# Two transformer layers with attention, gated feed-forward and mixture of experts

A Trainium2 kernel in raw Bass, and a series of changes to it. Each change is traced through the code, then its result is given.

Each attention layer loops over 16 key-value heads, and each head is a turn of `n` steps in which every engine runs its own program and meets the others only through counting semaphores. At a step the tensor engine forms causal scores, VectorE adds the bias and takes the row extreme, and ScalarE exponentiates one step behind. `LAG` steps later the probabilities are transposed in chunks through the two banks `core.TP` and split into a rounded part `PH` (ScalarE) and a remainder `PL` (VectorE). Groups of four query tiles are then multiplied by the values in `core.O`, copied to `o_sb`, projected, scaled by reciprocal row sums and added into `core.x`. Meanwhile the next query and key projections pass through `core.PJ`, with GpSimd computing low-order parts; `at(i, per_turn, count)` turns a count within a head into a running semaphore value.

## The inputs

The reference program's inputs, by name, type and shape:

~~~text
L0_attn_inputs: float32 [2, 1024, 128]
L0_attn_W_qkv: float32 [128, 4096]
L0_attn_W_out: float32 [2048, 128]
L0_ffn_w_gate: int32 [384, 128]
L0_ffn_w_up: int32 [384, 128]
L0_ffn_w_down: int32 [128, 384]
L1_attn_Wq: float32 [128, 1024]
L1_attn_Wk: float32 [128, 1024]
L1_attn_Wv: float32 [128, 1024]
L1_attn_Wo: float32 [1024, 128]
L1_attn_bo: float32 [128]
L1_ffn_gate_w: float32 [8, 128]
L1_ffn_w1: float32 [8, 128, 128]
L1_ffn_b1: float32 [8, 128]
L1_ffn_w2: float32 [8, 128, 128]
L1_ffn_b2: float32 [8, 128]
~~~

## The kernel

This version passes the check below. Parts that the changes do not touch are left out, as marked.

~~~python
import numpy as np
import concourse.bass as bass
from concourse import mybir
from contextlib import ExitStack
F32 = mybir.dt.float32
F32R = mybir.dt.float32r
I32 = mybir.dt.int32
ALU = mybir.AluOpType
ACT = mybir.ActivationFunctionType
AX = mybir.AxisListType
P = 128
C = 128
BATCH = 2
SEQ = 1024
TOK = BATCH * SEQ
NT = TOK // P
QT = SEQ // P
D = 64
KVH = 16
FH = 384
E = 8
LAG = 3
CAP = int(1.25 * TOK / E)
EPS = 1e-5
MASKED = -1e34
LANES = 4
def alibi_slopes(n):
    base = 2.0 ** (-2.0 ** (-(np.log2(n) - 3)))
    return (base ** np.arange(1, n + 1, dtype=np.float32)).astype(np.float32)
class Core:
    def __init__(self, nc, ctx):
        self.nc = nc
        def sb(name, shape, dt=F32):
            return ctx.enter_context(nc.sbuf_tensor(name, shape, dt))
        def ps(name, cols):
            return ctx.enter_context(nc.psum_tensor(name, [P, cols], F32))
# ... lines 37 to 44 left out
def wait_apart(eng, sem, value, passed):
    wait(eng, sem, value)
    if not isinstance(value, int):
        eng.sem_inc(passed, 1)
def wait(eng, sem, value):
    if isinstance(value, int) and value <= 0:
        return
    eng.wait_ge(sem, value)
class Norm:
    def __init__(self, core, ctx, name, exact):
        nc = core.nc
        self.core, self.exact = core, exact
        def sb(n, shape, dt=F32):
            return ctx.enter_context(nc.sbuf_tensor(f"{name}_{n}", shape, dt))
        def sem(n):
            return ctx.enter_context(nc.semaphore(f"{name}_{n}"))
# ... lines 61 to 76 left out
    STEPS = NT // LANES
    def vector(self, dve, hi=None, lo=None):
        nc, x = self.core.nc, self.core.x
        n = [0]
        def then(ins):
            n[0] += 1
            ins.then_inc(self.dve_done, 1)
            dve.wait_ge(self.dve_done, n[0])
        def wide(ap):
            return ap.unsqueeze(2).broadcast_to([P, LANES, C])
# ... lines 87 to 105 left out
        if not self.exact:
            for g in range(self.STEPS):
                cols = slice(g * 512, (g + 1) * 512)
                dve.wait_ge(self.rounded, g + 1)
                nc.vector.tensor_tensor(lo[:, cols], self.core.TP[g % 2][:], hi[:, cols].bitcast(F32),
                                        ALU.subtract).then_inc(self.split, 1)
    def scalar(self, act, hi=None):
        nc = self.core.nc
        for g in range(self.STEPS):
            s = slice(g * LANES, (g + 1) * LANES)
            act.wait_ge(self.var_ready, g + 1)
            nc.scalar.activation(self.std[:, s], self.var[:, s], ACT.Sqrt).then_inc(self.std_ready, 1)
        for g in range(self.STEPS):
            act.wait_ge(self.turned, g + 1)
            out = self.xT if self.exact else hi
            nc.scalar.activation(out[:, g * 512:(g + 1) * 512], self.core.TP[g % 2][:], ACT.Copy)\
                .then_inc(self.rounded, 1)
    def tensor(self, pe):
        nc = self.core.nc
        for g in range(self.STEPS):
            pe.wait_ge(self.xn_ready, g + 1)
            if g >= 2:
                pe.wait_ge(self.rounded if self.exact else self.split, g - 1)
            for n in range(LANES):
                last = nc.tensor.transpose(self.core.TP[g % 2][:, n * P:(n + 1) * P],
                                           self.xn[:, g * LANES + n, :], self.core.ident[:])
            last.then_inc(self.turned, 1)
class Attention:
    def __init__(self, core, ctx, name, nq, w_q, w_k, w_out, slopes):
        nc = core.nc
        self.core, self.nq, self.name = core, nq, name
        self.w_q, self.w_k, self.w_out = w_q, w_k, w_out
        self.alibi = slopes is not None
        self.n = 2 * nq * QT
        self.groups = self.n // 4
        self.chunks = 12 * self.n // QT
        self.parts = 1 + nq
        self.proj = 2 * self.parts
        self.when = {2: ([0, 3, 5, 8, 11, 13], [3, 4, 7, 9, 11, 13]),
                     1: ([0, 1, 3, 5], [1, 3, 4, 5])}[nq]
        self.weights_step = self.n // 2 - 2
        def sb(n, shape, dt=F32):
            return ctx.enter_context(nc.sbuf_tensor(f"{name}_{n}", shape, dt))
        def sem(n):
            return ctx.enter_context(nc.semaphore(f"{name}_{n}"))
        self.xh = sb("xh", [P, TOK], F32R)
        self.xl = sb("xl", [P, TOK], F32R)
        self.V = sb("V", [P, NT, KVH * D])
        if self.alibi:
            self.rel = sb("rel", [P, SEQ])
            self.slopes = sb("slopes", [P, nq * KVH])
            self.slope = sb("slope", [P, nq])
        self.bias = [sb(f"bias{h}", [P, SEQ]) for h in range(nq if self.alibi else 1)]
    def loop_memory(self, ctx):
        nc, name, nq = self.core.nc, self.name, self.nq
        def sb(n, shape, dt=F32):
            return ctx.enter_context(nc.sbuf_tensor(f"{name}_{n}", shape, dt))
        def sem(n):
            return ctx.enter_context(nc.semaphore(f"{name}_{n}"))
# ... lines 165 to 205 left out
    def place(self, s):
        s %= self.n
        return s // (self.nq * QT), (s // QT) % self.nq, s % QT
    def first_chunk(self, s):
        t = s % QT
        return (s // QT) * 12 + (t if t < 4 else 4 + 2 * (t - 4))
    def score_banks(self, s):
        first = self.first_chunk(s) % 4
        return self.core.scores[:, first * 512:first * 512 + (s % QT + 1) * P]
    def scores_free(self, s):
        users = [k for k in range(s - 4, s)
                 if {c % 4 for c in range(self.first_chunk(k), self.end_chunk(k))}
                 & {c % 4 for c in range(self.first_chunk(s), self.end_chunk(s))}]
        return max(users) + 1
    def end_chunk(self, s):
        return self.first_chunk(s) + (1 if s % QT < 4 else 2)
    def at(self, i, per_turn, count):
        return i * per_turn + count
    def projections(self, s, last):
        half = self.n // 2
        phase, k = s // half, s % half
        if s >= self.n or (phase == 1 and last):
            return None
        at = self.when[phase]
        return (1 - phase, at.index(k)) if k in at else None
    def projected(self, s, last):
        half = self.n // 2
        steps = list(self.when[0]) + ([] if last else [half + k for k in self.when[1]])
        return self.proj + sum(k <= s for k in steps)
    def outputs(self, s):
        return (s - LAG - 4) // 4
    def steps(self, first, last):
        for s in range(self.n + (LAG + 5 if last else 0)):
            def live(k):
                return k < self.n and (k >= 0 or not first)
            yield s, live
    def part_of(self, b, m):
        part, cols = m // 2, slice((m % 2) * 512, (m % 2) * 512 + 512)
        return part, cols
    def sync(self, sp):
        w_q, w_k, w_out, nq = self.w_q, self.w_k, self.w_out, self.nq
        def load(j):
# ... lines 248 to 262 left out
    def gpsimd(self, pool):
        nc, n, nq = self.core.nc, self.n, self.nq
        PJ = 2 * self.proj
        def w_lo(j, before):
            wait(pool, *before)
            wait(pool, self.w_hi, j + 1)
            wait(pool, self.qk_loaded, (j + 1) * 32)
            for twice in range(2):
                last = nc.gpsimd.tensor_tensor(self.w_proj[:, :, 1, twice, :], self.raw_qk[:],
                                               self.w_proj[:, :, 0, twice, :].bitcast(F32), ALU.subtract)
            last.then_inc(self.w_lo, 1)
            return self.w_lo, j + 1
        def v_lo(j, b, count, before):
            wait(pool, *before)
            wait(pool, self.v_hi, count)
            nc.gpsimd.tensor_tensor(self.VS[b][:, :, 1, :], self.V[:, b * QT:(b + 1) * QT, bass.ds(j * D, D)],
                                    self.VS[b][:, :, 0, :].bitcast(F32), ALU.subtract).then_inc(self.v_lo, 1)
            return self.v_lo, count
        def w_o(j, freed, before):
            wait(pool, *before)
            wait(pool, self.out_loaded, (j + 1) * 32)
            wait_apart(pool, self.out_done, freed, self.pool_passed)
            nc.gpsimd.tensor_copy(self.w_o[:], self.raw_out[:]).then_inc(self.w_o_ready, 1)
            return self.w_o_ready, j + 1
        def bias(j, h, freed, count, before):
            wait(pool, *before)
            wait_apart(pool, self.maxed, freed, self.pool_passed)
            nc.gpsimd.tensor_copy(self.slope[:, h:h + 1], self.slopes[:, bass.ds(j * nq + h, 1)])\
                .then_inc(self.slope_ready, 1)
            wait_apart(pool, self.slope_ready, count, self.pool_passed)
            nc.gpsimd.tensor_tensor(self.bias[h][:], self.rel[:],
                                    self.slope[:, h:h + 1].broadcast_to([P, SEQ]), ALU.mult)\
                .then_inc(self.bias_ready, 1)
            return self.bias_ready, count
        def project_lo(b, m, event, before):
            part, cols = self.part_of(b, m)
            wait(pool, *before)
            wait(pool, self.pj_hi, event + 1)
            if part == 0:
                hi, lo, rows = self.KH[b][:, cols], self.KL[b][:, cols], slice(0, P)
            else:
                hi = lo = self.Q[b][part - 1][D:P, cols]
                rows = slice(D, P)
            nc.gpsimd.tensor_tensor(lo, self.pj_copy[m % 2][rows, :], hi.bitcast(F32), ALU.subtract)\
                .then_inc(self.pj_lo, 1)
            return self.pj_lo, event + 1
        def turn(i, last, before):
            for s in range(n):
                if pj := self.projections(s, last):
                    phase = s // (n // 2)
                    before = project_lo(*pj, self.at(i, PJ, self.proj * (1 + phase) + pj[1]), before)
                if s == 1 and nq == 2:
                    before = bias(i, 1, self.at(i, n, 0), self.at(i, nq, 2), before)
                if s == 5:
                    before = w_o(i, self.at(i, self.groups, 0), before)
                if s == 6:
                    before = v_lo(i, 1, self.at(i, 2, 2), before)
                if last:
                    continue
                if s == self.weights_step:
                    before = w_lo(i + 1, before)
                if s == n // 2 + 6:
                    before = v_lo(i + 1, 0, self.at(i, 2, 3), before)
                if self.alibi and s == n - (nq - 1) * QT + 2:
                    before = bias(i + 1, 0, self.at(i, n, n - (nq - 1) * QT), self.at(i, nq, nq + 1), before)
        before = w_lo(0, (self.w_lo, 0))
        before = v_lo(0, 0, 1, before)
        if self.alibi:
            before = bias(0, 0, 0, 1, before)
        for m in range(self.proj):
            before = project_lo(0, m, m, before)
        turn(0, False, before)
        def end_of_turn(i):
            return (self.bias_ready, self.at(i, nq, 1)) if self.alibi else (self.v_lo, self.at(i, 2, 1))
        with pool.Fori(1, KVH - 1) as i:
            turn(i, False, end_of_turn(i))
        turn(KVH - 1, True, end_of_turn(KVH - 1))
    def scalar(self, act):
        nc, n, nq = self.core.nc, self.n, self.nq
        G, CH, PJ = self.groups, self.chunks, 2 * self.proj
        def w_hi(j, freed):
            wait(act, self.qk_loaded, (j + 1) * 32)
            wait(act, self.pj_done, freed)
            for twice in range(2):
                last = nc.scalar.activation(self.w_proj[:, :, 0, twice, :], self.raw_qk[:], ACT.Copy)
            last.then_inc(self.w_hi, 1)
        def v_hi(j, b, freed):
            wait(act, self.valued, freed)
            nc.scalar.activation(self.VS[b][:, :, 0, :], self.V[:, b * QT:(b + 1) * QT, bass.ds(j * D, D)],
                                 ACT.Copy).then_inc(self.v_hi, 1)
        def project_hi(b, m, event, freed):
            part, cols = self.part_of(b, m)
            wait(act, self.pj_done, event + 1)
            wait(act, self.scored, freed)
            out = self.KH[b] if part == 0 else self.Q[b][part - 1]
            nc.scalar.activation(out[:, cols], self.core.PJ[:], ACT.Copy)
            wait(act, self.pj_lo, event - 1)
            rows = slice(0, P) if part == 0 else slice(D, P)
            nc.scalar.activation(self.pj_copy[m % 2][rows, :], self.core.PJ[rows, :], ACT.Copy).then_inc(self.pj_hi, 1)
        def round_probs(i, e, c):
            b, h, t = self.place(e)
            g = t // 4
            wait(act, self.turned, self.at(i, CH, c + 1))
            if t % 4 == 0:
                wait(act, self.valued, self.at(i, G, e // 4 - 1))
            k0 = 4 * (c - self.first_chunk(e))
            nk = min(4, t + 1 - k0)
            nc.scalar.activation(self.PH[g][:, k0:k0 + nk, (t % 4) * P:(t % 4 + 1) * P],
                                 self.core.TP[c % 2][:, 0:nk * P].rearrange("p (k q) -> p k q", q=P),
                                 ACT.Copy).then_inc(self.p_hi, 1)
        def turn(i, first, last):
            for s, live in self.steps(first, last):
                if live(s - LAG):
                    round_probs(i, s - LAG, self.first_chunk(s - LAG))
                e = s - LAG - 4
                if e % 4 == 3 and live(e):
                    q = e // 4
                    wait(act, self.valued, self.at(i, G, q + 1))
                    wait(act, self.out_done, self.at(i, G, q - 1))
                    nc.scalar.activation(self.o_sb[q % 2][:], self.core.O[:], ACT.Copy).then_inc(self.o_copied, 1)
                e = s - 1
                if live(e):
                    b, h, t = self.place(e)
                    nk = (t + 1) * P
                    wait(act, self.maxed, self.at(i, n, e + 1))
                    nc.scalar.activation(self.prob[e % 4][:, 0:nk], self.prob[e % 4][:, 0:nk], ACT.Exp,
                                         bias=self.neg_max[:, e % 4:e % 4 + 1], scale=-1.0,
                                         accum_out=self.row_sum[:, e % 16:e % 16 + 1]).then_inc(self.exped, 1)
                if live(s - LAG):
                    for c in range(self.first_chunk(s - LAG) + 1, self.end_chunk(s - LAG)):
                        round_probs(i, s - LAG, c)
                if pj := self.projections(s, last):
                    phase = s // (n // 2)
                    project_hi(*pj, self.at(i, PJ, self.proj * (1 + phase) + pj[1]),
                               self.at(i, n, phase * (n // 2)))
                if s == 6:
                    v_hi(i, 1, self.at(i, G, 0))
                if s == self.weights_step and not last:
                    w_hi(i + 1, self.at(i, PJ, 2 * self.proj))
                if s == n // 2 + 6 and not last:
                    v_hi(i + 1, 0, self.at(i, G, G // 2))
# ... lines 404 to 411 left out
    def vector(self, dve):
        nc, n, nq = self.core.nc, self.n, self.nq
        G, CH, PJ = self.groups, self.chunks, 2 * self.proj
        def rest_of_probs(i, e, c):
            b, h, t = self.place(e)
            g = t // 4
            wait(dve, self.p_hi, self.at(i, CH, c + 1))
            k0 = 4 * (c - self.first_chunk(e))
            nk = min(4, t + 1 - k0)
            cols = slice((t % 4) * P, (t % 4 + 1) * P)
            nc.vector.tensor_tensor(self.PL[g][:, k0:k0 + nk, cols],
                                    self.core.TP[c % 2][:, 0:nk * P].rearrange("p (k q) -> p k q", q=P),
                                    self.PH[g][:, k0:k0 + nk, cols].bitcast(F32), ALU.subtract).then_inc(self.p_lo, 1)
        def turn(i, first, last):
            for s, live in self.steps(first, last):
                if live(s - LAG):
                    rest_of_probs(i, s - LAG, self.first_chunk(s - LAG))
                if s < n:
                    b, h, t = self.place(s)
                    nk = (t + 1) * P
                    if self.alibi and t == 0 and b == 0:
                        wait(dve, self.bias_ready, self.at(i, nq, h + 1))
                    wait(dve, self.turned, self.at(i, CH, self.end_chunk(s - 4)))
                    wait_apart(dve, self.scored, self.at(i, n, s + 1), self.passed)
                    nc.vector.tensor_tensor_reduce(
                        out=self.prob[s % 4][:, 0:nk], in0=self.score_banks(s),
                        in1=self.bias[h if self.alibi else 0][:, SEQ - nk:SEQ], scale=-1.0 / 8, scalar=3e38,
                        op0=ALU.add, op1=ALU.min, accum_out=self.neg_max[:, s % 4:s % 4 + 1]).then_inc(self.maxed, 1)
                e = s - LAG - 5
                if e % 4 == 3 and live(e):
                    q = e // 4
                    b, h, t = self.place(e)
                    r = 4 * (q % 4)
                    wait(dve, self.exped, self.at(i, n, e + 1))
                    nc.vector.reciprocal(self.recip[:, r:r + 4], self.row_sum[:, r:r + 4]).then_inc(self.recip_done, 1)
                    wait(dve, self.recip_done, self.at(i, G, q + 1))
                    wait(dve, self.out_done, self.at(i, G, q + 1))
                    wait(dve, self.added, self.at(i, G, q))
                    for k in range(4):
                        x = self.core.x[:, b * QT + t - 3 + k, :]
                        last_add = nc.vector.scalar_tensor_tensor(
                            out=x, in0=self.core.PJ[:, k * C:(k + 1) * C], scalar=self.recip[:, r + k:r + k + 1],
                            in1=x, op0=ALU.mult, op1=ALU.add)
                    last_add.then_inc(self.added, 1)
                if live(s - LAG):
                    for c in range(self.first_chunk(s - LAG) + 1, self.end_chunk(s - LAG)):
                        rest_of_probs(i, s - LAG, c)
        turn(0, True, False)
        with dve.Fori(1, KVH - 1) as i:
            turn(i, False, False)
        turn(KVH - 1, False, True)
    def tensor(self, pe):
        nc, n, nq = self.core.nc, self.n, self.nq
        G, CH, PJ = self.groups, self.chunks, 2 * self.proj
        def project(b, m, event, weights, outputs):
            part, cols = self.part_of(b, m)
            tok = slice(b * SEQ + cols.start, b * SEQ + cols.stop)
            if m == 0:
                wait(pe, self.w_lo, weights)
            wait(pe, self.pj_hi, event)
            wait(pe, self.added, outputs)
            w = [self.w_proj[:, part, k, :, :].rearrange("c a d -> c (a d)") for k in range(2)]
            nc.tensor.matmul(self.core.PJ[:], w[0], self.xh[:, tok], start=True, stop=False)
            nc.tensor.matmul(self.core.PJ[:], w[1], self.xh[:, tok], start=False, stop=False)
            nc.tensor.matmul(self.core.PJ[:], w[0], self.xl[:, tok], start=False, stop=True)\
                .then_inc(self.pj_done, 1)
        def turn_probs(i, e, c):
            b, h, t = self.place(e)
            wait(pe, self.exped, self.at(i, n, e + 1))
            wait(pe, self.p_lo, self.at(i, CH, c - 1))
            k0 = 4 * (c - self.first_chunk(e))
            for k in range(k0, min(k0 + 4, t + 1)):
                mm = nc.tensor.transpose(self.core.TP[c % 2][:, (k - k0) * P:(k - k0 + 1) * P],
                                         self.prob[e % 4][:, k * P:(k + 1) * P], self.core.ident[:])
            mm.then_inc(self.turned, 1)
        def turn(i, first, last):
            for s, live in self.steps(first, last):
                if live(s - LAG):
                    turn_probs(i, s - LAG, self.first_chunk(s - LAG))
                if s < n:
                    b, h, t = self.place(s)
                    if s % (n // 2) == 0:
                        wait(pe, self.pj_lo, self.at(i, PJ, self.proj * (1 + b)))
                    wait(pe, self.maxed, self.at(i, n, self.scores_free(s)))
                    q = self.Q[b][h][:, t * P:(t + 1) * P]
                    for k0 in range(0, (t + 1) * P, 512):
                        k1 = min(k0 + 512, (t + 1) * P)
                        out = self.score_banks(s)[:, k0:k1]
                        nc.tensor.matmul(out, q, self.KH[b][:, k0:k1], start=True, stop=False)
                        mm = nc.tensor.matmul(out, q, self.KL[b][:, k0:k1], start=False, stop=True)
                    mm.then_inc(self.scored, 1)
                for piece in range(2):
                    e = s - LAG - 2 - piece
                    if e % 4 != 3 or not live(e):
                        continue
                    b, h, t = self.place(e)
                    g, q = t // 4, e // 4
                    if piece == 0:
                        wait(pe, self.p_lo, self.at(i, CH, self.end_chunk(e)))
                        wait(pe, self.o_copied, self.at(i, G, q))
                        if e % (n // 2) == 3:
                            wait(pe, self.v_lo, self.at(i, 2, 2 * (e // n) + 1 + b))
                    half = (t + 1) // 2
                    for k in range(piece * half, (piece + 1) * half):
                        lo = max(0, k - 4 * g) * P
                        v = self.VS[b][:, k, :, :].rearrange("k a d -> k (a d)")
                        nc.tensor.matmul(self.core.O[:, lo:512], v, self.PH[g][:, k, lo:512],
                                         start=(k == 0), stop=False)
                        mm = nc.tensor.matmul(self.core.O[:, lo:512], v, self.PL[g][:, k, lo:512],
                                              start=False, stop=(k == t))
                    if piece == 1:
                        mm.then_inc(self.valued, 1)
                if live(s - LAG):
                    for c in range(self.first_chunk(s - LAG) + 1, self.end_chunk(s - LAG)):
                        turn_probs(i, s - LAG, c)
                if pj := self.projections(s, last):
                    phase = s // (n // 2)
                    project(*pj, self.at(i, PJ, self.proj * (1 + phase) + pj[1]), self.at(i, 1, 1 + phase),
                            self.at(i, G, self.outputs(s)))
                e = s - LAG - 4
                if e % 4 == 3 and live(e):
                    b, h, t = self.place(e)
                    q = e // 4
                    wait(pe, self.o_copied, self.at(i, G, q + 1))
                    wait(pe, self.added, self.at(i, G, q))
                    wait(pe, self.pj_hi, self.at(i, PJ, self.projected(s, last)))
                    if e == 3:
                        wait(pe, self.w_o_ready, self.at(i, 1, 1))
                    for k in range(4):
                        mm = nc.tensor.matmul(self.core.PJ[:, k * C:(k + 1) * C],
                                              self.o_sb[q % 2][:, k * P:(k + 1) * P], self.w_o[:, h, :],
                                              start=True, stop=True)
                    mm.then_inc(self.out_done, 1)
        for m in range(self.proj):
            project(0, m, m, 1, 0)
        turn(0, True, False)
        with pe.Fori(1, KVH - 1) as i:
            turn(i, False, False)
        turn(KVH - 1, False, True)
def attention_layer(core, name, nq, w_q, w_k, w_v, w_out, slopes, x_in=None, bo=None):
    nc = core.nc
    with ExitStack() as ctx:
        att = Attention(core, ctx, name, nq, w_q, w_k, w_out, slopes)
        with ExitStack() as c1:
            norm = Norm(core, c1, name + "_norm", exact=False)
            wv = c1.enter_context(nc.sbuf_tensor(f"{name}_wv", [P, KVH * D], F32))
            wvh = c1.enter_context(nc.sbuf_tensor(f"{name}_wvh", [P, KVH * D], F32R))
            wvl = c1.enter_context(nc.sbuf_tensor(f"{name}_wvl", [P, KVH * D], F32R))
            bo_row = c1.enter_context(nc.sbuf_tensor(f"{name}_bo", [1, C], F32))
            def sem(n):
                return c1.enter_context(nc.semaphore(f"{name}_{n}"))
# ... lines 563 to 568 left out
            def _(sp):
                if x_in is not None:
                    for g in range(4):
                        sp.dma_start(core.x[:, 4 * g:4 * g + 4, :],
                                     x_in[4 * g * P:4 * (g + 1) * P, :].rearrange("(n p) c -> p n c", p=P))\
                            .then_inc(x_loaded, 16)
                sp.dma_start(wv[:], w_v).then_inc(wv_loaded, 16)
                if bo is not None:
                    sp.dma_start(bo_row[:], bo.rearrange("(a c) -> a c", a=1)).then_inc(bo_loaded, 16)
            @block.gpsimd
            def _(pool):
                if x_in is not None:
                    nc.gpsimd.memset(core.ident[:], 0.0).then_inc(const_step, 1)
                    nc.gpsimd.memset(core.ones_row[:], 1.0).then_inc(const_step, 1)
                    pool.wait_ge(const_step, 2)
                    nc.gpsimd.affine_select(out=core.ident[:], in_=core.ident[:], compare_op=ALU.not_equal,
# ... lines 585 to 592 left out
                else:
                    nc.gpsimd.memset(table[:], 0.0).then_inc(const_step, 1)
                pool.wait_ge(const_step, 3 if x_in is not None else 1)
                nc.gpsimd.affine_select(out=table[:], in_=table[:], compare_op=ALU.is_ge, fill=MASKED,
                                        base=SEQ - P, pattern=[[-1, SEQ]], channel_multiplier=1)
# ... lines 598 to 612 left out
            def _(act):
                norm.scalar(act, att.xh)
                act.wait_ge(wv_loaded, 16)
                nc.scalar.activation(wvh[:], wv[:], ACT.Copy).then_inc(wv_hi, 1)
                for t in range(NT):
                    act.wait_ge(v_done, t + 1)
                    nc.scalar.activation(att.V[:, t, 0:512], core.S[t % 2][:, 0:512], ACT.Copy).then_inc(v_act, 1)
            @block.tensor
            def _(pe):
# ... lines 622 to 630 left out
                for t in range(NT):
# ... lines 632 to 635 left out
                    for half in range(2):
# ... lines 637 to 640 left out
                        mm = nc.tensor.matmul(out, xl, wvh[:, cols], start=False, stop=True)
                    mm.then_inc(v_done, 1)
        with ExitStack() as c2:
            att.loop_memory(c2)
            block = c2.enter_context(nc.Block())
            @block.sync
            def _(sp):
                att.sync(sp)
            @block.gpsimd
            def _(pool):
                att.gpsimd(pool)
            @block.scalar
            def _(act):
                att.scalar(act)
            @block.vector
            def _(dve):
                att.vector(dve)
            @block.tensor
            def _(pe):
                att.tensor(pe)
def feed_forward(core, w_gate, w_up, w_down):
    nc = core.nc
    NF = FH // P
    SCALE = float(np.float32(1.0 / 127.0))
    with ExitStack() as ctx:
        norm = Norm(core, ctx, "ffn_norm", exact=True)
        def sb(n, shape, dt=F32):
            return ctx.enter_context(nc.sbuf_tensor(f"ffn_{n}", shape, dt))
        def sem(n):
            return ctx.enter_context(nc.semaphore(f"ffn_{n}"))
# ... lines 671 to 680 left out
        def _(sp):
            for k, w in enumerate((w_gate, w_up)):
                sp.dma_start(w_int[k][:], w.rearrange("(n f) c -> f n c", f=P)).then_inc(loaded, 16)
            sp.dma_start(w_int[2][:], w_down.rearrange("c (n f) -> c n f", f=P)).then_inc(loaded, 16)
        @block.gpsimd
        def _(pool):
            pool.wait_ge(loaded, 48)
            for k in range(3):
                nc.gpsimd.tensor_scalar(w_f[k][:], w_int[k][:], SCALE, None, ALU.mult).then_inc(dequant, 1)
        @block.tensor
        def _(pe):
            for k in range(3):
                pe.wait_ge(dequant, k + 1)
                for n in range(NF):
                    mm = nc.tensor.transpose(core.S[k % 2][:, (512 * (k // 2)) + n * P:(512 * (k // 2)) + (n + 1) * P],
                                             w_f[k][:, n, :], core.ident[:])
                mm.then_inc(turned, 1)
            norm.tensor(pe)
            pe.wait_ge(copied, 3)
            def down(c):
                pe.wait_ge(hidden, NF * (c + 1))
                if c >= 1:
                    pe.wait_ge(added, c)
                for k in range(4):
                    for f in range(NF):
                        mm = nc.tensor.matmul(core.O[:, k * C:(k + 1) * C], h[c % 2][:, f, k * P:(k + 1) * P],
                                              w_T[2][:, f, :], start=(f == 0), stop=(f == NF - 1))
                mm.then_inc(downed, 1)
            for c in range(4):
                pe.wait_ge(norm.rounded, c + 1)
# ... lines 711 to 724 left out
        def _(act):
            for k in range(3):
                act.wait_ge(turned, k + 1)
                o = 512 * (k // 2)
                nc.scalar.activation(w_T[k][:], core.S[k % 2][:, o:o + FH].rearrange("p (n c) -> p n c", c=P),
                                     ACT.Copy).then_inc(copied, 1)
            norm.scalar(act)
            for u in range(4 * NF):
                act.wait_ge(gated, u + 1)
                if u >= 2:
                    act.wait_ge(hidden, u - 1)
                nc.scalar.activation(silu[u % 2][:], core.S[u % 2][:, 0:512], ACT.Silu).then_inc(silued, 1)
        @block.vector
        def _(dve):
            norm.vector(dve)
            def add(c):
                dve.wait_ge(downed, c + 1)
                x = core.x[:, 4 * c:4 * c + 4, :]
                nc.vector.tensor_tensor(x, core.O[:].rearrange("p (n c) -> p n c", c=C), x, ALU.add)\
                    .then_inc(added, 1)
            for c in range(4):
                for f in range(NF):
# ... lines 747 to 751 left out
                    nc.vector.tensor_tensor(h[c % 2][:, f, :], core.S[u % 2][:, 512:1024], silu[u % 2][:],
                                            ALU.mult).then_inc(hidden, 1)
                if c >= 1:
                    add(c - 1)
            add(3)
def mixture(core, gate_w, w1, b1, w2, b2):
    nc = core.nc
    with ExitStack() as ctx:
        norm = Norm(core, ctx, "moe_norm", exact=True)
        def sb(n, shape, dt=F32):
            return ctx.enter_context(nc.sbuf_tensor(f"moe_{n}", shape, dt))
        factor = sb("factor", [P, NT, E])
        any_kept = sb("any_kept", [1, 1], I32)
        with ExitStack() as c1:
            def sb1(n, shape, dt=F32):
                return c1.enter_context(nc.sbuf_tensor(f"gate_{n}", shape, dt))
            def sem(n):
                return c1.enter_context(nc.semaphore(f"gate_{n}"))
# ... lines 770 to 781 left out
            def _(sp):
                sp.dma_start(gw[:], gate_w).then_inc(loaded, 16)
            @block.gpsimd
            def _(pool):
                nc.gpsimd.memset(ones[:], 1.0).then_inc(consts, 1)
                nc.gpsimd.iota(order[:], pattern=[[-1, E]], base=E, channel_multiplier=0,
                               allow_small_or_imprecise_dtypes=True).then_inc(consts, 1)
            @block.tensor
            def _(pe):
                pe.wait_ge(loaded, 16)
                nc.tensor.transpose(core.PJ[:, 0:E], gw[:], core.ident[0:E, 0:E]).then_inc(gw_turned, 1)
                norm.tensor(pe)
                pe.wait_ge(gw_copied, 1)
                pe.wait_ge(norm.rounded, norm.STEPS)
                for t in range(NT):
                    mm = nc.tensor.matmul(core.PJ[:, t * E:(t + 1) * E], norm.xT[:, t * P:(t + 1) * P], gwT[:],
                                          start=True, stop=True)
                mm.then_inc(logits_done, 1)
                pe.wait_ge(consts, 2)
                pe.wait_ge(counted, 1)
                nc.tensor.matmul(core.O[:, 0:E], ones[:], count[:], start=True, stop=True).then_inc(summed, 1)
            @block.scalar
            def _(act):
                act.wait_ge(gw_turned, 1)
                nc.scalar.activation(gwT[:], core.PJ[:, 0:E], ACT.Copy).then_inc(gw_copied, 1)
                norm.scalar(act)
                act.wait_ge(shifted, 1)
                nc.scalar.activation(probs[:], left[:], ACT.Exp).then_inc(exped, 1)
# ... lines 810 to 813 left out
                def then(ins):
                    n[0] += 1
                    ins.then_inc(dve_done, 1)
                    dve.wait_ge(dve_done, n[0])
                def by_row(ap):
                    return ap.unsqueeze(2).broadcast_to([P, NT, E])
                def by_expert(ap):
                    return ap.unsqueeze(1).broadcast_to([P, NT, E])
# ... lines 822 to 830 left out
                def top(p, out):
                    then(nc.vector.reduce_max(most[:], p[:], AX.X))
                    then(nc.vector.tensor_tensor(score[:], p[:], by_row(most[:]), ALU.is_equal))
                    then(nc.vector.tensor_tensor(score[:], score[:], by_expert(order[:]), ALU.mult))
                    then(nc.vector.reduce_max(most[:], score[:], AX.X))
                    then(nc.vector.tensor_tensor(out[:], score[:], by_row(most[:]), ALU.is_equal))
# ... lines 837 to 848 left out
def experts(core, xT, factor, any_kept, w1, b1, w2, b2):
    nc = core.nc
    CH = 4
    with ExitStack() as ctx:
        def sb(n, shape, dt=F32):
            return ctx.enter_context(nc.sbuf_tensor(f"exp_{n}", shape, dt))
        def sem(n):
            return ctx.enter_context(nc.semaphore(f"exp_{n}"))
# ... lines 857 to 868 left out
                def load(e):
                    wait(sp, downed, e * CH)
                    one = bass.ds(e, 1)
                    sp.dma_start(w[0][:], w1[one, :, :].rearrange("e f c -> (e f) c")).then_inc(loaded, 16)
                    sp.dma_start(w[1][:], w2[one, :, :].rearrange("e g f -> (e g) f")).then_inc(loaded, 16)
                    sp.dma_start(b1_col[:], b1[one, :].rearrange("e f -> f e")).then_inc(loaded, 16)
                    sp.dma_start(b2_row[:], b2[one, :]).then_inc(loaded, 16)
# ... lines 876 to 879 left out
        def _(pe):
            kept = pe.value_load(any_kept[0:1, 0:1], min_val=0, max_val=1)
            with pe.If(kept > 0):
                def expert(e):
                    wait(pe, loaded, (e + 1) * 64)
                    for k in range(2):
                        mm = nc.tensor.transpose(core.TP[k][:, 0:P], w[k][:], core.ident[:])
                    mm.then_inc(turned, 1)
                    wait(pe, copied, e + 1)
                    def down(c):
                        wait(pe, silued, e * CH + (c + 1))
                        wait(pe, added, e * CH + (c - 1))
                        for k in range(4):
                            out = out_bank[c % 2][:, k * P:(k + 1) * P]
                            nc.tensor.matmul(out, h[c % 2][:, k * P:(k + 1) * P], wT[1][:], start=True, stop=False)
                            mm = nc.tensor.matmul(out, core.ones_row[:], b2_row[:], start=False, stop=True)
                        mm.then_inc(downed, 1)
                    for c in range(CH):
                        wait(pe, silued, e * CH + (c - 1))
# ... lines 899 to 907 left out
        def _(act):
            kept = act.value_load(any_kept[0:1, 0:1], min_val=0, max_val=1)
            with act.If(kept > 0):
                def expert(e):
                    wait(act, turned, e + 1)
                    wait(act, downed, e * CH)
                    for k in range(2):
                        last = nc.scalar.activation(wT[k][:], core.TP[k][:, 0:P], ACT.Copy)
                    last.then_inc(copied, 1)
                    for c in range(CH):
                        wait(act, upped, e * CH + (c + 1))
                        wait(act, downed, e * CH + (c - 1))
                        nc.scalar.activation(h[c % 2][:], core.S[c % 2][:, 0:512], ACT.Silu, bias=b1_col[:, 0:1])\
                            .then_inc(silued, 1)
# ... lines 922 to 925 left out
        def _(dve):
            kept = dve.value_load(any_kept[0:1, 0:1], min_val=0, max_val=1)
            with dve.If(kept > 0):
                def expert(e):
                    for c in range(CH):
                        wait(dve, downed, e * CH + (c + 1))
                        wait(dve, added, e * CH + c)
                        for k in range(4):
                            t = 4 * c + k
                            last = nc.vector.scalar_tensor_tensor(
                                out=core.x[:, t, :], in0=out_bank[c % 2][:, k * P:(k + 1) * P],
                                scalar=factor[:, t, bass.ds(e, 1)], in1=core.x[:, t, :], op0=ALU.mult, op1=ALU.add)
                        last.then_inc(added, 1)
                expert(0)
                with dve.Fori(1, E) as e:
                    expert(e)
def store(core, out):
    nc = core.nc
    with nc.semaphore("stored") as stored, nc.Block() as block:
        @block.sync
        def _(sp):
            sp.dma_start(out.rearrange("(n p) c -> p n c", p=P), core.x[:]).then_inc(stored, 16)
            sp.wait_ge(stored, 16)
# ... lines 949 to 962 left out
_INS = ['L0_attn_inputs', 'L0_attn_W_qkv', 'L0_attn_W_out', 'L0_ffn_w_gate', 'L0_ffn_w_up', 'L0_ffn_w_down',
        'L1_attn_Wq', 'L1_attn_Wk', 'L1_attn_Wv', 'L1_attn_Wo', 'L1_attn_bo',
        'L1_ffn_gate_w', 'L1_ffn_w1', 'L1_ffn_b1', 'L1_ffn_w2', 'L1_ffn_b2']
def kernel(**inputs):
# ... lines 967 to 971 left out
    for name in _INS:
        a = np.ascontiguousarray(inputs[name])
        arrays[name] = a
        aps[name] = nc.dram_tensor(name, a.shape, mybir.dt.from_np(a.dtype), kind="ExternalInput").ap()
    out = nc.dram_tensor("out", (BATCH, SEQ, C), F32, kind="ExternalOutput").ap()
# ... lines 977 to 980 left out
~~~

## The check

Each version is built for the chip and then run in the instruction-level simulator with its race detector on. The run must end, and the outputs must be finite and agree with the reference within bounds. A version can fail by a data race (a PSUM bank conflict among them), a semaphore race, a deadlock, NaN or inf, wrong values, a read of memory that it has not written, or a refusal by the build. The simulator fills memory that was never written with NaN and refuses most reads of bytes that still belong to an earlier tile.

## Change 1, to the kernel above

~~~diff
--- before.py
+++ after.py
@@ -141,8 +141,6 @@
         self.chunks = 12 * self.n // QT
         self.parts = 1 + nq
         self.proj = 2 * self.parts
-        self.when = {2: ([0, 3, 5, 8, 11, 13], [3, 4, 7, 9, 11, 13]),
-                     1: ([0, 1, 3, 5], [1, 3, 4, 5])}[nq]
         self.weights_step = self.n // 2 - 2
         def sb(n, shape, dt=F32):
             return ctx.enter_context(nc.sbuf_tensor(f"{name}_{n}", shape, dt))
@@ -226,14 +224,8 @@
         phase, k = s // half, s % half
         if s >= self.n or (phase == 1 and last):
             return None
-        at = self.when[phase]
+        at = {2: ([0, 2, 6, 8, 10, 13], [2, 4, 6, 8, 10, 13]), 1: ([0, 2, 3, 5], [1, 2, 4, 6])}[self.nq][phase]
         return (1 - phase, at.index(k)) if k in at else None
-    def projected(self, s, last):
-        half = self.n // 2
-        steps = list(self.when[0]) + ([] if last else [half + k for k in self.when[1]])
-        return self.proj + sum(k <= s for k in steps)
-    def outputs(self, s):
-        return (s - LAG - 4) // 4
     def steps(self, first, last):
         for s in range(self.n + (LAG + 5 if last else 0)):
             def live(k):
@@ -290,8 +282,7 @@
             nc.gpsimd.tensor_copy(self.slope[:, h:h + 1], self.slopes[:, bass.ds(j * nq + h, 1)])\
                 .then_inc(self.slope_ready, 1)
             wait_apart(pool, self.slope_ready, count, self.pool_passed)
-            nc.gpsimd.tensor_tensor(self.bias[h][:], self.rel[:],
-                                    self.slope[:, h:h + 1].broadcast_to([P, SEQ]), ALU.mult)\
+            nc.gpsimd.tensor_scalar(self.bias[h][:], self.rel[:], self.slope[:, h:h + 1], None, ALU.mult)\
                 .then_inc(self.bias_ready, 1)
             return self.bias_ready, count
         def project_lo(b, m, event, before):
@@ -437,6 +428,9 @@
                         out=self.prob[s % 4][:, 0:nk], in0=self.score_banks(s),
                         in1=self.bias[h if self.alibi else 0][:, SEQ - nk:SEQ], scale=-1.0 / 8, scalar=3e38,
                         op0=ALU.add, op1=ALU.min, accum_out=self.neg_max[:, s % 4:s % 4 + 1]).then_inc(self.maxed, 1)
+                if live(s - LAG):
+                    for c in range(self.first_chunk(s - LAG) + 1, self.end_chunk(s - LAG)):
+                        rest_of_probs(i, s - LAG, c)
                 e = s - LAG - 5
                 if e % 4 == 3 and live(e):
                     q = e // 4
@@ -450,12 +444,9 @@
                     for k in range(4):
                         x = self.core.x[:, b * QT + t - 3 + k, :]
                         last_add = nc.vector.scalar_tensor_tensor(
-                            out=x, in0=self.core.PJ[:, k * C:(k + 1) * C], scalar=self.recip[:, r + k:r + k + 1],
+                            out=x, in0=self.core.O[:, k * C:(k + 1) * C], scalar=self.recip[:, r + k:r + k + 1],
                             in1=x, op0=ALU.mult, op1=ALU.add)
                     last_add.then_inc(self.added, 1)
-                if live(s - LAG):
-                    for c in range(self.first_chunk(s - LAG) + 1, self.end_chunk(s - LAG)):
-                        rest_of_probs(i, s - LAG, c)
         turn(0, True, False)
         with dve.Fori(1, KVH - 1) as i:
             turn(i, False, False)
@@ -463,13 +454,12 @@
     def tensor(self, pe):
         nc, n, nq = self.core.nc, self.n, self.nq
         G, CH, PJ = self.groups, self.chunks, 2 * self.proj
-        def project(b, m, event, weights, outputs):
+        def project(b, m, event, weights):
             part, cols = self.part_of(b, m)
             tok = slice(b * SEQ + cols.start, b * SEQ + cols.stop)
             if m == 0:
                 wait(pe, self.w_lo, weights)
             wait(pe, self.pj_hi, event)
-            wait(pe, self.added, outputs)
             w = [self.w_proj[:, part, k, :, :].rearrange("c a d -> c (a d)") for k in range(2)]
             nc.tensor.matmul(self.core.PJ[:], w[0], self.xh[:, tok], start=True, stop=False)
             nc.tensor.matmul(self.core.PJ[:], w[1], self.xh[:, tok], start=False, stop=False)
@@ -508,7 +498,7 @@
                     g, q = t // 4, e // 4
                     if piece == 0:
                         wait(pe, self.p_lo, self.at(i, CH, self.end_chunk(e)))
-                        wait(pe, self.o_copied, self.at(i, G, q))
+                        wait(pe, self.added, self.at(i, G, q))
                         if e % (n // 2) == 3:
                             wait(pe, self.v_lo, self.at(i, 2, 2 * (e // n) + 1 + b))
                     half = (t + 1) // 2
@@ -521,29 +511,26 @@
                                               start=False, stop=(k == t))
                     if piece == 1:
                         mm.then_inc(self.valued, 1)
+                if pj := self.projections(s, last):
+                    phase = s // (n // 2)
+                    project(*pj, self.at(i, PJ, self.proj * (1 + phase) + pj[1]), self.at(i, 1, 1 + phase))
                 if live(s - LAG):
                     for c in range(self.first_chunk(s - LAG) + 1, self.end_chunk(s - LAG)):
                         turn_probs(i, s - LAG, c)
-                if pj := self.projections(s, last):
-                    phase = s // (n // 2)
-                    project(*pj, self.at(i, PJ, self.proj * (1 + phase) + pj[1]), self.at(i, 1, 1 + phase),
-                            self.at(i, G, self.outputs(s)))
                 e = s - LAG - 4
                 if e % 4 == 3 and live(e):
                     b, h, t = self.place(e)
                     q = e // 4
                     wait(pe, self.o_copied, self.at(i, G, q + 1))
-                    wait(pe, self.added, self.at(i, G, q))
-                    wait(pe, self.pj_hi, self.at(i, PJ, self.projected(s, last)))
                     if e == 3:
                         wait(pe, self.w_o_ready, self.at(i, 1, 1))
                     for k in range(4):
-                        mm = nc.tensor.matmul(self.core.PJ[:, k * C:(k + 1) * C],
+                        mm = nc.tensor.matmul(self.core.O[:, k * C:(k + 1) * C],
                                               self.o_sb[q % 2][:, k * P:(k + 1) * P], self.w_o[:, h, :],
                                               start=True, stop=True)
                     mm.then_inc(self.out_done, 1)
         for m in range(self.proj):
-            project(0, m, m, 1, 0)
+            project(0, m, m, 1)
         turn(0, True, False)
         with pe.Fori(1, KVH - 1) as i:
             turn(i, False, False)
~~~

The change puts the output product in `core.O` instead of `core.PJ`, reschedules projections, reorders `project` and `rest_of_probs`, and computes the bias with `tensor_scalar`. Two things are to be checked: whether `o_copied` and `added` keep every write to `core.O` behind the last read of its previous contents, and whether `pj_hi` alone protects `core.PJ` with the new projection steps free of circular waits.

For the group ending at e = 4q + 3, value matmuls write `core.O` at tensor steps e + 5 and e + 6, and the `o_sb` copy reads it after `valued` q + 1. The product overwrites it at e + 7 after `o_copied` q + 1, and the adds read it at VectorE step e + 8 after `out_done` q + 1. The next group's values, at step e + 9, wait for `added` q + 1. Every write follows the last read, and the moved `rest_of_probs` needs from that tensor step only transposes issued before its product.

`core.PJ` is now written by `project` alone and read by the two activations of `project_hi`; the second raises `pj_hi`, and the Trainium skill calls ScalarE's queue strict FIFO. `project` waits for the previous event, which belongs to an earlier step or to the calls before the first turn. `project_hi` needs `pj_lo` two events back. GpSimd's `w_o` awaits the product of tensor step 6; reaching it takes `project_hi` of index 1 (`nq` 2) or 3 (`nq` 1), hence `project_lo` of index -1 or 1, both queued before `w_o`. No circle closes, and `tensor_scalar` forms the same product behind the same `slope_ready` wait.

Verdict: it passes the check.

Result: the version passed the check.

## Change 2, on top of change 1

~~~diff
--- before.py
+++ after.py
@@ -227,7 +227,7 @@
         at = {2: ([0, 2, 6, 8, 10, 13], [2, 4, 6, 8, 10, 13]), 1: ([0, 2, 3, 5], [1, 2, 4, 6])}[self.nq][phase]
         return (1 - phase, at.index(k)) if k in at else None
     def steps(self, first, last):
-        for s in range(self.n + (LAG + 5 if last else 0)):
+        for s in range(self.n + (LAG + 4 if last else 0)):
             def live(k):
                 return k < self.n and (k >= 0 or not first)
             yield s, live
@@ -365,7 +365,7 @@
             for s, live in self.steps(first, last):
                 if live(s - LAG):
                     round_probs(i, s - LAG, self.first_chunk(s - LAG))
-                e = s - LAG - 4
+                e = s - LAG - 3
                 if e % 4 == 3 and live(e):
                     q = e // 4
                     wait(act, self.valued, self.at(i, G, q + 1))
@@ -431,7 +431,7 @@
                 if live(s - LAG):
                     for c in range(self.first_chunk(s - LAG) + 1, self.end_chunk(s - LAG)):
                         rest_of_probs(i, s - LAG, c)
-                e = s - LAG - 5
+                e = s - LAG - 4
                 if e % 4 == 3 and live(e):
                     q = e // 4
                     b, h, t = self.place(e)
@@ -491,7 +491,7 @@
                         mm = nc.tensor.matmul(out, q, self.KL[b][:, k0:k1], start=False, stop=True)
                     mm.then_inc(self.scored, 1)
                 for piece in range(2):
-                    e = s - LAG - 2 - piece
+                    e = s - LAG - 1 - piece
                     if e % 4 != 3 or not live(e):
                         continue
                     b, h, t = self.place(e)
@@ -500,7 +500,7 @@
                         wait(pe, self.p_lo, self.at(i, CH, self.end_chunk(e)))
                         wait(pe, self.added, self.at(i, G, q))
                         if e % (n // 2) == 3:
-                            wait(pe, self.v_lo, self.at(i, 2, 2 * (e // n) + 1 + b))
+                            wait(pe, self.v_lo, self.at(i, 2, 1 + b))
                     half = (t + 1) // 2
                     for k in range(piece * half, (piece + 1) * half):
                         lo = max(0, k - 4 * g) * P
@@ -517,7 +517,7 @@
                 if live(s - LAG):
                     for c in range(self.first_chunk(s - LAG) + 1, self.end_chunk(s - LAG)):
                         turn_probs(i, s - LAG, c)
-                e = s - LAG - 4
+                e = s - LAG - 3
                 if e % 4 == 3 and live(e):
                     b, h, t = self.place(e)
                     q = e // 4
~~~

The change runs the value matmuls, the `o_sb` copy, the output product and the residual add one step earlier, shortens the drain by a step, and simplifies the `v_lo` wait. Two things are to be checked: whether `1 + b` names the right `v_lo` count for every `e` reaching that wait, negative ones included, and whether each earlier wait on `p_lo`, `valued`, `out_done` and `added` can still be met.

For piece 0, `e = s - LAG - 1 - piece` is s - 4, so the only negative value passing `e % 4 != 3` is -1, at s = 3. There `e % (n // 2)` is 15 or 7, never 3. The wait is therefore reached with e = 3 (b = 0) and e = n // 2 + 3 (b = 1), where e // n is 0. GpSimd raises `v_lo` to 2i + 1 for batch 0 of head i and to 2i + 2 for batch 1, which is `self.at(i, 2, 1 + b)`.

For e = 4q + 3 the values start at tensor step e + 4. Their `p_lo` count and `added` q both come from VectorE step e + 3, which needs transposes and scores of tensor step e + 3 and the product of e + 2. The copy at ScalarE step e + 6 awaits `valued` from tensor step e + 5. The product at e + 6 awaits that copy, which needs of that tensor step only transposes issued earlier in it. The adds at e + 7 await `out_done` from e + 6. Every wait points backwards, and the last group, e = n - 1, is added at s = n + 6, the final step of the shortened range.

Verdict: it passes the check.

Result: the version passed the check.

## Change 3, on top of change 1

~~~diff
--- before.py
+++ after.py
@@ -304,9 +304,9 @@
                     before = project_lo(*pj, self.at(i, PJ, self.proj * (1 + phase) + pj[1]), before)
                 if s == 1 and nq == 2:
                     before = bias(i, 1, self.at(i, n, 0), self.at(i, nq, 2), before)
+                if s == 4:
+                    before = w_o(i, self.at(i, self.groups, 0), before)
                 if s == 5:
-                    before = w_o(i, self.at(i, self.groups, 0), before)
-                if s == 6:
                     before = v_lo(i, 1, self.at(i, 2, 2), before)
                 if last:
                     continue
~~~

In `gpsimd`, the change issues `w_o` at step 4 instead of 5 and `v_lo` for batch 1 at step 5 instead of 6. Two things are to be checked: whether the tensor engine can reach the `out_done` count that `w_o` awaits without any `project_lo` now queued behind it, and whether `v_hi` can arrive while `v_lo` precedes the step-6 `project_lo`.

`w_o` waits for `out_done` at i * G, raised by the product of e = -1 at tensor step 6. With `nq` 1 the projections stand at 0, 2, 3 and 5, so `project_lo` of index 3 is now behind `w_o`. Tensor step 5 needs `project_hi` of index 2, which needs `pj_lo` of index 0; ScalarE's `project_hi` of index 3 needs index 1. Both are ahead of `w_o`. With `nq` 2 index 2, at step 6, is behind it; its `project` needs `project_hi` of index 1, hence `project_lo` of the previous turn's last event. The scores await `pj_lo` only at steps 0 and n // 2, so step 6 is reached.

`v_hi` for batch 1 is issued at ScalarE step 6 after `valued` i * G, which tensor step 5 raises once the previous head has finished with `VS[1]`. With `nq` 2 the `project_hi` of index 2 stands before it and, of GpSimd, needs only `pj_lo` of index 0, queued at step 0. With `nq` 1 step 6 has no projection. `v_hi` therefore arrives, `v_lo` runs, and the `project_lo` behind it follows.

Verdict: it passes the check.

Result: the version passed the check.
